# Transformer layer: time-modulated attention with bias and mask, then feed-forward network

A Trainium2 kernel in raw Bass, and a series of changes to it. Each change is traced through the code, then its result is given.

The kernel runs a setup block, an attention stage and a feed-forward stage, each with one instruction queue per engine, ordered by counting semaphores, which `Tally` wraps in the two stages. The attention stage walks 16 heads of 4 blocks, 64 slots a batch, through the modes `START`, `FIRST`, `MIDDLE`, `LAST` and `END`. In slot (j, i) the tensor engine scores head j + 1, runs projection fills into `ps_fill` and transposes block i of head j into `ps_probT`; the vector engine adds the bias and takes the maximum, the scalar engine takes `Exp`, and both copy blocks into `probT`. Each finished group of four heads is multiplied with `V` during the next group's first head, normalised through `rsumT` and stored to `ctx_dram` by the sync engine. `Tally.credit` in `START` supplies the counts that batch -1 would have left.

## The inputs

The reference program's inputs, by name, type and shape:

~~~text
x: float32 [16, 512, 512]
itok_B_34_63: int32 [16]
fside_Bx16xSxS_0: float32 [16, 16, 512, 512]
condB_theta: float32 [16]
condB_phi: float32 [16]
mask_Bx1xSxS_bk0: bool [16, 1, 512, 512]
L0_cond_W_ada: float32 [512, 1024]
L0_cond_b_ada: float32 [1024]
L0_cond_Wq: float32 [512, 512]
L0_cond_bq: float32 [512]
L0_cond_Wk: float32 [512, 512]
L0_cond_bk: float32 [512]
L0_cond_Wv: float32 [512, 512]
L0_cond_bv: float32 [512]
L0_cond_Wo: float32 [512, 512]
L0_cond_bo: float32 [512]
L0_cond_W1: float32 [512, 2048]
L0_cond_b1: float32 [2048]
L0_cond_W2: float32 [2048, 512]
L0_cond_b2: float32 [512]
L0_cond_g2: float32 [512]
L0_cond_beta2: float32 [512]
~~~

## The kernel

This version passes the check below. Parts that the changes do not touch are left out, as marked.

~~~python
import math
from contextlib import ExitStack
import numpy as np
import concourse.bass as bass
from concourse import mybir
from concourse.alu_op_type import AluOpType as ALU
F32 = mybir.dt.float32
F32R = mybir.dt.float32r
BF16 = mybir.dt.bfloat16
I32 = mybir.dt.int32
U8 = mybir.dt.uint8
ACT = mybir.ActivationFunctionType
P = 128
EPS = 1e-5
SIGMOID_RATE = 1.702
MASKED = -3.0e38
LOWEST = 3.0e38
ROUND = 12582912.0
TWO_PI_1 = 6.28125
TWO_PI_2 = float(np.float32(round((2 * math.pi - TWO_PI_1) * 2**20) / 2**20))
TWO_PI_3 = 2 * math.pi - TWO_PI_1 - TWO_PI_2
NUM_STEPS, RESCALE = 100.0, 4000.0
class Tally:
    def __init__(self, sem, per, unit=1):
        self.sem, self.per, self.unit = sem, per, unit
    def at(self, batch, index):
        return (batch + 1) * (self.per * self.unit) + (index + 1) * self.unit
    def wait(self, eng, batch, index):
        eng.wait_ge(self.sem, self.at(batch, index))
    def credit(self, eng, events):
        eng.sem_inc(self.sem, events * self.unit)
def layer_program(nc, x, steps, bias, theta, phi, mask, W_ada, b_ada, Wq, bq, Wk, bk, Wv, bv, Wo, bo,
                  W1, b1, W2, b2, g2, beta2, freqs, out):
    B, S, D = x.shape
    H = bias.shape[1]
    F = W1.shape[1]
    NT, NC = S // P, D // P
    assert (S, D, H, F % P) == (512, 512, 16, 0) and B > 2
    ctx_dram = nc.dram_tensor("context_t", (B, D, S), F32, kind="Internal").ap()
    k_dram = nc.dram_tensor("k_parts", (2, 2, P, S), F32, kind="Internal").ap()
    xmod_dram = nc.dram_tensor("modulated_t", (B, D, S), F32, kind="Internal").ap()
    whole = ExitStack()
    with whole:
        def keep(name, shape, dt=F32):
            return whole.enter_context(nc.sbuf_tensor(name, shape, dt))
# ... lines 46 to 54 left out
def setup_block(nc, steps, theta, phi, W_ada, b_ada, W_qkv, b_qkv, freqs, ident, mod, rot, half_pow, WH, WL, bqk,
                bv_rows):
    B = steps.shape[0]
    D = W_ada.shape[0]
    NC = D // P
    NE = 2 * NC
    HALF = NC // 2
    QSCALE = 1.0 / math.sqrt(32)
    PI_BELOW = 3.1415925
    with ExitStack() as local:
        def sb(name, shape, dt=F32):
            return local.enter_context(nc.sbuf_tensor(name, shape, dt))
        def sem(name):
            return local.enter_context(nc.semaphore(name))
        wada = sb("wada", [P, NC, 2 * D])
        wst = sb("wst", [P, 3, NC, D])
        NA = HALF + 2
# ... lines 72 to 81 left out
        ps = local.enter_context(nc.psum_tensor("ps_setup", [P, 512], F32))
# ... lines 83 to 85 left out
        with nc.Block() as block:
# ... lines 87 to 105 left out
            def _(pool):
                pool.memset(ident[:, :], 0.0).then_inc(pooled, 1)
                pool.memset(half_pow[:, :], -0.5).then_inc(pooled, 1)
                pool.wait_ge(pooled, 2)
                pool.affine_select(out=ident[:, :], in_=ident[:, :], compare_op=ALU.not_equal, fill=1.0, base=0,
                                   pattern=[[-1, P]], channel_multiplier=1).then_inc(pooled, 1)
            @block.vector
            def _(dve):
                dve.wait_ge(small_in, 16 * 6)
                dve.tensor_copy(tf[:, :], ti[:, :]).then_inc(made, 1)
                dve.wait_ge(made, 1)
                dve.tensor_scalar(tq[:, :], tf[:, :], 1.0 / NUM_STEPS, None, ALU.mult).then_inc(made, 1)
                dve.wait_ge(made, 2)
                dve.scalar_tensor_tensor(tr[:, :], tq[:, :], -64.0, tf[:, :], ALU.mult, ALU.add).then_inc(made, 1)
# ... lines 120 to 126 left out
                dve.wait_ge(made, 6)
                dve.tensor_scalar(tq[:, :], tq[:, :], RESCALE, None, ALU.mult).then_inc(made, 1)
                dve.wait_ge(made, 7)
                for half in range(2):
# ... lines 131 to 138 left out
                dve.wait_ge(made, 13)
                dve.tensor_scalar(turns[:, :, :], turns[:, :, :], ROUND, None, ALU.add).then_inc(made, 1)
                dve.wait_ge(made, 14)
                dve.tensor_scalar(turns[:, :, :], turns[:, :, :], -ROUND, None, ALU.add).then_inc(made, 1)
                for n, part in enumerate((TWO_PI_1, TWO_PI_2, TWO_PI_3)):
                    dve.wait_ge(made, 15 + n)
                    dve.scalar_tensor_tensor(ang[:, :, :], turns[:, :, :], -part, ang[:, :, :], ALU.mult, ALU.add)\
                        .then_inc(made, 1)
                dve.wait_ge(made, 18)
                dve.tensor_scalar(ang[:, NA:, :], ang[:, NA:, :], math.pi / 2, None, ALU.add).then_inc(made, 1)
                dve.wait_ge(made, 19)
                dve.tensor_scalar(ang[:, :, :], ang[:, :, :], PI_BELOW, -PI_BELOW, ALU.min, ALU.max)\
# ... lines 151 to 156 left out
                dve.wait_ge(made, 23)
                dve.tensor_scalar(silu2[:, :, :], silu2[:, :, :], 0.5, None, ALU.mult).then_inc(made, 1)
                dve.wait_ge(tab, 1)
                dve.wait_ge(late_in, 16 * 4)
# ... lines 161 to 164 left out
                dve.wait_ge(made, 25)
                dve.tensor_scalar(mod[:, 0, :, :], mod[:, 0, :, :], 1.0, None, ALU.add).then_inc(made, 1)
                dve.tensor_scalar(bqk[:, 0, :], bqk_in[:, 0, :], QSCALE, None, ALU.mult).then_inc(made, 1)
                dve.tensor_copy(bqk[:, 1, :], bqk_in[:, 1, :]).then_inc(made, 1)
                for n in range(3):
# ... lines 170 to 173 left out
            def _(act):
                act.wait_ge(made, 20)
                act.activation(trig[:, :, :], ang[:, :, :], ACT.Sin).then_inc(act_made, 1)
                act.wait_ge(act_made, 1)
                act.activation(trig_tanh[:, :, :], trig[:, :, :], ACT.Tanh, scale=0.5).then_inc(act_made, 1)
                act.wait_ge(w_in[0], 16)
                act.mul(wst[:, 0, :, :], wst[:, 0, :, :], QSCALE).then_inc(scaled, 1)
                act.wait_ge(scaled, 1)
                for n in range(3):
                    act.wait_ge(w_in[n], 16)
                    for c in range(NC):
                        act.activation(WH[n][:, c, :], wst[:, n, c, :], ACT.Copy).then_inc(scaled, 1)
            @block.tensor
            def _(pe):
                pe.wait_ge(wada_in, 16)
                pe.wait_ge(made, 24)
                for o in range(NE):
                    for c in range(NC):
                        e = c if c < HALF else NA + c - HALF
                        mm = pe.matmul(ps[:, o * B:(o + 1) * B], wada[:, c, o * P:(o + 1) * P], silu2[:, e, :],
                                       start=(c == 0), stop=(c == NC - 1))
                mm.then_inc(tab, 1)
def attention_stage(nc, stage, x, steps, bias, theta, phi, mask, W_ada, b_ada, W_qkv, b_qkv, freqs, ident, mod, rot,
                    half_pow, ctx_dram, xmod_dram, k_dram):
    B, S, D = x.shape
    H = bias.shape[1]
    HD = D // H
    NT = S // P
    NC = D // P
    GH = P // HD
    NG = H // GH
    def sb(name, shape, dt=F32):
        return stage.enter_context(nc.sbuf_tensor(name, shape, dt))
    def sem(name):
        return stage.enter_context(nc.semaphore(name))
    WH = [sb(f"w{n}_hi", [P, NC, D], F32R) for n in "qkv"]
    WL = [sb(f"w{n}_lo", [P, NC, D], F32R) for n in "qkv"]
# ... lines 211 to 215 left out
    XH = sb("x_hi", [P, NC, S], F32R)
    XL = sb("x_lo", [P, NC, S], F32R)
# ... lines 218 to 220 left out
    V = sb("v", [P, NT, D])
# ... lines 222 to 236 left out
    def bank(name, n=1):
        t = stage.enter_context(nc.psum_tensor(name, [P, n, 512], F32))
        return t
# ... lines 240 to 245 left out
    TL = H * NT
# ... lines 247 to 277 left out
    q_rows_in = [[Tally(sem(f"q_rows_in{i}_{h}"), NG // 2, 16 * 3) for h in range(GH)]
                 for i in range(2)]
    k_stored = Tally(sem("k_stored"), NG, 16 * 2)
    k_rows_in = [Tally(sem(f"k_rows_in{i}"), NG // 2, 16 * 3) for i in range(2)]
    ctx_out = [Tally(sem(f"ctx_out{i}"), NG // 2, 16) for i in range(2)]
    xmod_out = [Tally(sem(f"xmod_out{i}"), NC // 2, 16) for i in range(2)]
    UNITS = 3 * NC
    spread = [(0, 4, [("v", 0)]),
              (4, 6, [("v", 1), ("v", 2), ("v", 3)]),
              (10, 5, [("kq", 2)]),
              (20, 11, [("kq", 3)]),
              (32, 6, [("x", c) for c in range(NC)]),
              (40, 7, [("kq", 4)]),
              (51, 12, [("kq", 5)])]
    order = []
    units = {}
    for first, n, fs in spread:
        todo = []
        for kind, i in fs:
            for f in [(k, i) for k in kind]:
                order.append(f)
                todo += [(f, u) for u in range(1 if kind == "x" else UNITS)]
        for k, unit in enumerate(todo):
            units.setdefault(first + k * n // len(todo), []).append(unit)
    stack_at = {}
    for g in range(2, NG + 2):
        first = (g - 1) * GH * NT
        for n in range(3 * GH):
            stack_at.setdefault(first + n, []).append((("q", g), n // 3, n % 3))
        stack_at[first] = [(("k", g), "store", 0), (("k", g), "store", 1)] + stack_at[first]
        for r in range(3):
            stack_at[first + 4 + r].append((("k", g), "load", r))
    complete = {f: slot for slot in sorted(units) for f, _ in units[slot]}
    qk_order = [f for f in order if f[0] in "qk"]
    assert len(order) % 2 == 0 and len(qk_order) == 2 * NG
    START, FIRST, MIDDLE, LAST, END = "start", "first", "middle", "last", "end"
    WHOLE = (FIRST, MIDDLE, LAST)
    AHEAD = (START, FIRST, MIDDLE)
    def runs(mode, f):
        if mode in (FIRST, MIDDLE):
            return True
        ahead = f[0] == "x" or (f[0] in "qk" and f[1] >= NG)
        return ahead if mode == START else (not ahead if mode == LAST else False)
    def slots(mode):
        heads = range(3) if mode == END else range(H)
        return [(j, i) for j in heads for i in range(NT)]
    def completed_at(mode, j, i):
        return [f for f in order if complete[f] == NT * j + i and runs(mode, f)]
    def score_tile(mode, b, j, i):
        if j + 1 < H:
            return (b, j + 1, i) if mode in WHOLE else None
        return (b + 1, 0, i) if mode in AHEAD else None
    def copy_out(eng, parity, done, copy, mode, b, j, i):
        if i > 0 or j > 0:
            if mode not in WHOLE:
                return
            j, i = (j, i - 1) if i > 0 else (j - 1, NT - 1)
        else:
            if mode not in (MIDDLE, LAST, END):
                return
            b, j, i = b - 1, H - 1, NT - 1
        if i % 2 == parity:
            turned.wait(eng, b, NT * j + i)
            if j % GH == 0:
                pv_done.wait(eng, b, NT * (j // GH) + i)
            copy(probT[:, j % GH, i, :], ps_probT[:, i % 2, :]).then_inc(done.sem, 1)
    def group_before(mode, b, g):
        if mode == START or (mode, g) == (FIRST, 0) or (mode == END and g > 0):
            return None
        return (b - 1, NG - 1) if g == 0 else (b, g - 1)
    def group_of(f):
        n = f[1]
        return n // NG, n % NG, n % 2
    def batches(eng, body):
        body(START, -1)
        body(FIRST, 0)
        with eng.Fori(1, B - 1) as b:
            body(MIDDLE, b)
        body(LAST, B - 1)
        body(END, B)
    def rows_event(b, g):
        return (b - 1, 1) if g < 2 else (b, 0)
    def wait_rows(eng, mode, b, f):
        kind, n = f
        if mode == START and n == NG:
            return
        prev, pb = (n - 1, b) if n > 2 else (NG + 1, b - 1)
        if kind == "k":
            k_stored.wait(eng, pb, prev - 2)
        else:
            ahead, g, buf = group_of((kind, prev))
            for rows in q_rows_in[buf]:
                rows.wait(eng, *rows_event(pb + ahead, g))
    with nc.Block() as block:
        @block.sync
        def _(sp):
            def load_bias(b, u):
                h, half = u // 2, u % 2
                src = bias[bass.ds(b, 1), h, 2 * half * P:2 * (half + 1) * P, :].rearrange("o (t p) k -> p (o t) k", p=P)
                sp.dma_start(biasm[:, h % 2, 2 * half:2 * half + 2, :], src).then_inc(bias_in[u % 4].sem, 16)
            def load_x(b):
                sp.dma_start(xn[:, :, :], x[bass.ds(b, 1), :, :].rearrange("o (t p) d -> p (o t) d", p=P)).then_inc(x_in.sem, 16)
            def load_mask(b):
                sp.dma_start(mask_raw[:, :, :], mask[bass.ds(b, 1), 0, :, :].rearrange("o (t p) k -> p (o t) k", p=P)).then_inc(mask_in.sem, 16)
# ... lines 382 to 401 left out
            def body(mode, b):
# ... lines 403 to 417 left out
                for j, i in slots(mode):
                    t = score_tile(mode, b, j, i)
                    if t is not None and i % 2 == 1:
                        u = 2 * t[1] + i // 2 + 4
                        nb, nu = (t[0], u) if u < 2 * H else (t[0] + 1, u - 2 * H)
                        if not (mode == LAST and u >= 2 * H):
                            maxed.wait(sp, t[0], NT * t[1] + i)
                            load_bias(nb, nu)
                    for f, h, r in stack_at.get(NT * j + i, []):
                        if mode != END and runs(mode, f):
                            stack_rows(b, mode == START, f, h, r)
                    for f, h, r in stack_at.get(H * NT + NT * j + i, []):
                        if mode in WHOLE:
                            stack_rows(b - 1, mode == FIRST, f, h, r)
                    for f in completed_at(mode, j, i):
                        if f[0] == "x":
                            c = f[1]
                            xf_done.wait(sp, b, c)
                            sp.dma_start(xmod_dram[bass.ds(b + 1, 1), c * P:(c + 1) * P, :].rearrange("o p s -> p (o s)"),
                                         xf[:, c % 2, :]).then_inc(xmod_out[c % 2].sem, 16)
                    if (j, i) == (1, 0) and mode in (FIRST, MIDDLE):
                        xt_done.wait(sp, b - 1, NC - 1)
                        load_x(b + 1)
                        mask_ready.wait(sp, b, 0)
                        load_mask(b + 1)
                    g = j // GH
                    before = group_before(mode, b, g)
                    if (j % GH, i) == (2, 0) and before is not None:
                        ctx_done.wait(sp, b, g)
                        cb, cg = before
                        sp.dma_start(ctx_dram[bass.ds(cb, 1), cg * P:(cg + 1) * P, :].rearrange("o p s -> p (o s)"),
                                     rsumT[:, g % 2, :]).then_inc(ctx_out[g % 2].sem, 16)
                if mode == END:
                    ctx_out[0].wait(sp, B, 0)
                    ctx_out[1].wait(sp, B - 1, NG // 2 - 1)
                    for s in range(2):
                        xmod_out[s].wait(sp, B - 2, NC // 2 - 1)
            batches(sp, body)
        @block.gpsimd
        def _(pool):
            def body(mode, b):
                if mode == START:
# ... lines 460 to 462 left out
                    pool.tensor_tensor(rstd[:, :], var_eps[:, :], half_pow[:, :], ALU.pow).then_inc(pow_done.sem, 1)
                if mode in WHOLE:
                    mask_in.wait(pool, b - 1, 0)
                    masked.wait(pool, b - 1, TL // 2 - 1)
# ... lines 467 to 470 left out
                    for u in range(TL // 2):
                        if u == 12 and mode != LAST:
                            stats_done.wait(pool, b, 0)
                            pool.tensor_tensor(rstd[:, :], var_eps[:, :], half_pow[:, :], ALU.pow).then_inc(pow_done.sem, 1)
# ... lines 475 to 481 left out
        def _(pe):
            def wait_bank(mode, b, f):
                k = order.index(f) - 2
                if k < 0 and mode == START or k >= 0 and not runs(mode, order[k]):
                    return
                kind, n = order[k]
                ub = b if k >= 0 else b - 1
                if kind == "x":
                    xf_done.wait(pe, ub, n)
                elif kind == "v":
                    v_done.wait(pe, ub, n)
                else:
                    lo_done.wait(pe, ub, qk_order.index((kind, n)))
            def fill(mode, b, f, unit):
                kind, n = f
                ps = ps_fill[:, order.index(f) % 2, :]
                if unit == 0:
                    wait_bank(mode, b, f)
                if kind == "x":
                    if n == 0:
                        normed.wait(pe, b, NT - 1)
                    for t in range(NT):
                        mm = pe.transpose(ps[:, t * P:(t + 1) * P], xn[:, t, n * P:(n + 1) * P], ident[:, :])
                    mm.then_inc(xt_done.sem, 1)
                    return
                c, part = unit // 3, unit % 3
                if kind == "v":
                    cols = slice(n * P, (n + 1) * P)
                    left, right = (XH, XL, XH)[part][:, c, cols], (WH, WH, WL)[part][2][:, c, :]
                else:
                    q = "qk".index(kind)
                    _, g, _ = group_of(f)
                    cols = slice(g * P, (g + 1) * P)
                    if f == ("k", NG) and unit == 0:
                        xl_done.wait(pe, b, NC - 1)
                        xh_done.wait(pe, b, NC - 1)
                    left, right = (WH, WL, WH)[part][q][:, c, cols], (XH, XH, XL)[part][:, c, :]
                mm = pe.matmul(ps, left, right, start=(unit == 0), stop=(unit == UNITS - 1))
                if unit == UNITS - 1:
                    mm.then_inc(vproj_done.sem if kind == "v" else proj_done.sem, 1)
            def body(mode, b):
                if mode == START:
                    scored.credit(pe, TL)
                    turned.credit(pe, TL)
                    pv_done.credit(pe, NG * NT + NT)
                    proj_done.credit(pe, NG)
                    vproj_done.credit(pe, NT)
                    rt_done.credit(pe, NG + 1)
                for j, i in slots(mode):
                    g, h = j // GH, j % GH
                    before = group_before(mode, b, g)
                    if before is not None and h == 0:
                        pb, pg = before
                        ((outT_act if i % 2 == 0 else outT_dve)
                         .wait(pe, pb, 2 * (GH * pg + GH - 1) + i // 2))
                        if pg == 0:
# ... lines 538 to 540 left out
                        for hh in range(GH):
                            head = GH * pg + hh
                            mm = pe.matmul(ps_ctx[HD * hh:HD * (hh + 1), 0, :], V[:, i, HD * head:HD * (head + 1)],
                                           probT[:, hh, i, :], start=(i == 0), stop=(i == NT - 1),
                                           skip_group_check=True)
                        mm.then_inc(pv_done.sem, 1)
                    t = score_tile(mode, b, j, i)
                    if t is not None:
# ... lines 549 to 561 left out
                    def turn(blocks):
                        for tq in blocks:
                            mm = pe.transpose(ps_probT[:, i % 2, tq * P:(tq + 1) * P],
                                              prob[:, j % 2, tq, i * P:(i + 1) * P], ident[:, :])
                        return mm
                    def bank_free():
                        out = outT_act if i % 2 == 0 else outT_dve
                        if i >= 2:
                            out.wait(pe, b, 2 * j)
                        elif j > 0:
                            out.wait(pe, b, 2 * j - 1)
                        else:
                            out.wait(pe, b - 1, TL // 2 - 1)
                    fills = [unit for unit in units.get(NT * j + i, []) if mode != END and runs(mode, unit[0])]
                    early = len(fills) // 2 if i == 0 else len(fills)
                    for f, unit in fills[:early]:
                        fill(mode, b, f, unit)
                    if mode in WHOLE:
                        bank_free()
                        if i == 0:
                            exped.wait(pe, b, NT * j + NT - 2)
                            turn(range(NT - 1))
                    for f, unit in fills[early:]:
                        fill(mode, b, f, unit)
                    if mode in WHOLE:
                        if i == 0:
                            exped.wait(pe, b, NT * j + NT - 1)
                        turn((NT - 1,) if i == 0 else range(NT)).then_inc(turned.sem, 1)
                    if h == 1 and i == 0 and before is not None:
                        wide_done.wait(pe, b, g)
                        if g == 0:
# ... lines 593 to 601 left out
        def _(act):
            def body(mode, b):
                if mode == START:
                    exped.credit(act, TL)
                    outT_act.credit(act, TL // 2)
                    hi_done.credit(act, NG)
                    rt_out.credit(act, NG + 1)
                for j, i in slots(mode):
                    g, h = j // GH, j % GH
                    copy_out(act, 0, outT_act, lambda o, ps: act.activation(o, ps, ACT.Copy), mode, b, j, i)
                    t = score_tile(mode, b, j, i)
                    if t is not None:
                        tb, tj, ti = t
                        maxed.wait(act, tb, NT * tj + ti)
                        e = act.activation(prob[:, tj % 2, ti, :], prob[:, tj % 2, ti, :], ACT.Exp,
                                           bias=negmax[:, tj % 2, ti:ti + 1], scale=-1.0,
                                           accum_out=sums[:, (tj // GH) % 2, ti, tj % GH:tj % GH + 1])
                        e.then_inc(exped.sem, 1)
                    for f in completed_at(mode, j, i):
                        kind, n = f
                        ps = ps_fill[:, order.index(f) % 2, :]
                        if kind == "x":
                            xt_done.wait(act, b, n)
                            if n == 0:
                                mod_done.wait(act, b, 0)
                            if n >= 2:
                                xl_done.wait(act, b, n - 2)
                                xh_done.wait(act, b, n - 2)
                                xmod_out[n % 2].wait(act, b, 0)
                            elif mode != START:
                                xl_done.wait(act, b - 1, n + 2)
                                xh_done.wait(act, b - 1, n + 2)
                                xmod_out[n % 2].wait(act, b - 1, 1)
                            act.activation(xf[:, n % 2, :], ps, ACT.Identity, bias=mod_now[:, 1, n:n + 1],
                                           scale=mod_now[:, 0, n:n + 1]).then_inc(xf_done.sem, 1)
                            xf_done.wait(act, b, n)
                            if n == 0 and mode != START:
                                proj_done.wait(act, b, NG - 1)
                                vproj_done.wait(act, b, NT - 1)
                            act.activation(XH[:, n, :], xf[:, n % 2, :], ACT.Copy).then_inc(xh_done.sem, 1)
                        elif kind in "qk":
                            q = "qk".index(kind)
                            m = qk_order.index(f)
                            _, gg, buf = group_of(f)
                            proj_done.wait(act, b, m)
                            wait_rows(act, mode, b, f)
                            act.activation(hi[q][:, :], ps, ACT.Identity, bias=bqk[:, q, gg:gg + 1])\
                                .then_inc(hi_done.sem, 1)
                    if h == 1 and i == 1 and group_before(mode, b, g) is not None:
                        rt_done.wait(act, b, g)
                        ctx_out[g % 2].wait(act, b - 1 if g < 2 else b, NG // 2 - 1 if g < 2 else 0)
                        act.activation(rsumT[:, g % 2, :], ps_rsum[:, 0, :], ACT.Copy).then_inc(rt_out.sem, 1)
            batches(act, body)
        @block.vector
        def _(dve):
            def norm(mode, b, slot):
                if slot in range(12, 12 + NT):
                    t = slot - 12
                    if t == 0:
                        x_in.wait(dve, b, 0)
                    dve.bn_stats(stats[:, t, :], xn[:, t, :]).then_inc(dve_step, 1)
                if slot == 16:
                    dve.wait_ge(dve_step, steps_at(b, NT))
                    dve.sem_inc(dve_waited, 1)
                    for t in range(NT):
                        dve.bn_aggr(mean_var[:, t, :], stats[:, t, :]).then_inc(dve_step, 1)
                    dve.wait_ge(dve_step, steps_at(b, 2 * NT))
                    dve.tensor_scalar(var_eps[:, :], mean_var[:, :, 1], EPS, None, ALU.add).then_inc(stats_done.sem, 1)
                if slot in range(24, 24 + NT):
                    t = slot - 24
                    if t == 0:
                        pow_done.wait(dve, b, 0)
                    dve.tensor_scalar(xn[:, t, :], xn[:, t, :], mean_var[:, t, 0:1], rstd[:, t:t + 1],
                                      ALU.subtract, ALU.mult).then_inc(normed.sem, 1)
                if slot == 28:
                    if mode != START:
                        xf_done.wait(dve, b - 1, NC - 1)
                    dve.tensor_copy(mod_now[:, :, :], mod[:, :, :, bass.ds(b + 1, 1)].rearrange("p a c o -> p a (c o)"))\
                        .then_inc(mod_done.sem, 1)
            def steps_at(b, n):
                return (b + 1) * (2 * NT) + n
            def body(mode, b):
                if mode == START:
                    maxed.credit(dve, TL)
                    outT_dve.credit(dve, TL // 2)
                    lo_done.credit(dve, NG)
                    v_done.credit(dve, NT)
                    wide_done.credit(dve, NG + 1)
                    rsum_done.credit(dve, NG + 1)
                    ctx_done.credit(dve, NG + 1)
                for j, i in slots(mode):
                    g, h = j // GH, j % GH
                    if mode in AHEAD:
                        norm(mode, b, NT * j + i)
                    copy_out(dve, 1, outT_dve, dve.tensor_copy, mode, b, j, i)
                    t = score_tile(mode, b, j, i)
                    if t is not None:
                        tb, tj, ti = t
                        n = NT * tj + ti
                        scored.wait(dve, tb, n)
                        masked.wait(dve, tb, n // 2)
                        if ti == 0:
                            if tj >= 2:
                                turned.wait(dve, tb, NT * (tj - 2) + NT - 1)
                            else:
                                turned.wait(dve, tb - 1, NT * (tj + H - 2) + NT - 1)
                        dve.sem_inc(dve_waited, 1)
                        dve.tensor_tensor_reduce(prob[:, tj % 2, ti, :], ps_score[:, n % 2, :], biasm[:, tj % 2, ti, :],
                                                 -1.0, LOWEST, ALU.add, ALU.min,
                                                 negmax[:, tj % 2, ti:ti + 1]).then_inc(maxed.sem, 1)
                    for f in ([f for f in completed_at(mode, j, i) if f[0] == "v"]
                              + [f for f in completed_at(mode, j, i - 1) if f[0] in "kq"]
                              + [f for f in completed_at(mode, j, i - 2) if f[0] == "x"]):
                        kind, n = f
                        ps = ps_fill[:, order.index(f) % 2, :]
                        if kind == "x":
                            xh_done.wait(dve, b, n)
                            dve.tensor_tensor(XL[:, n, :], xf[:, n % 2, :], XH[:, n, :].bitcast(F32), ALU.subtract)\
                                .then_inc(xl_done.sem, 1)
                        elif kind == "v":
                            vproj_done.wait(dve, b, n)
                            pv_done.wait(dve, b, n)
                            dve.tensor_tensor(V[:, n, :], ps, bv_rows[:, :], ALU.add).then_inc(v_done.sem, 1)
                        else:
                            q = "qk".index(kind)
                            _, gg, _ = group_of(f)
                            hi_done.wait(dve, b, qk_order.index(f))
                            dve.scalar_tensor_tensor(lo[q][:, :], ps, bqk[:, q, gg:gg + 1], hi[q][:, :].bitcast(F32),
                                                     ALU.add, ALU.subtract).then_inc(lo_done.sem, 1)
                    before = group_before(mode, b, g)
                    if before is not None:
                        if h == 0 and i == 1:
                            pb, pg = before
                            exped.wait(dve, pb, NT * GH * (pg + 1) - 1)
                            dve.reciprocal(rsum[:, :, :], sums[:, pg % 2, :, :]).then_inc(rsum_done.sem, 1)
                        if h == 0 and i == 2:
                            rsum_done.wait(dve, b, g)
                            rt_done.wait(dve, b - 1 if g == 0 else b, NG - 1 if g == 0 else g - 1)
                            dve.tensor_copy(rsum_wide[:, :, :, :],
                                            rsum[:, :, :].unsqueeze(3).broadcast_to([P, NT, GH, HD]))\
                                .then_inc(wide_done.sem, 1)
                        if h == 1 and i == 3:
                            pv_done.wait(dve, b, NT * g + NT - 1)
                            rt_out.wait(dve, b, g)
                            dve.tensor_tensor(rsumT[:, g % 2, :], ps_ctx[:, 0, :], rsumT[:, g % 2, :], ALU.mult)\
                                .then_inc(ctx_done.sem, 1)
            batches(dve, body)
def load_ffn_block(nc, W1, b1, W2, b2, g2, beta2, Wo, bo, W1H, W1L, W2H, W2L, wo, b1_all, b1_half, bo_col, b2_rows):
    D, F = W1.shape
    NC, NF = D // P, F // P
    with ExitStack() as local:
        def sb(name, shape, dt=F32):
            return local.enter_context(nc.sbuf_tensor(name, shape, dt))
        def sem(name):
            return local.enter_context(nc.semaphore(name))
# ... lines 757 to 760 left out
        ps = local.enter_context(nc.psum_tensor("ps_load", [P, 512], F32))
# ... lines 762 to 765 left out
        Q = NF // 4
        with nc.Block() as block:
# ... lines 768 to 783 left out
            def _(act):
                act.wait_ge(cols_in, 64)
                for c in range(NC):
                    act.wait_ge(w1_in[c], 16)
                    act.activation(W1H[:, c, :], w1[:, c, :], ACT.Copy, scale=g2_col[:, c:c + 1]).then_inc(w1_hi, 1)
                for f in range(NF):
                    q = f // Q
                    if f % Q == 0:
                        act.wait_ge(w2_in[q % 2], 16 * (q // 2 + 1))
                    act.activation(W2H[:, f, :], w2[q % 2][:, f % Q, :], ACT.Copy).then_inc(w2_hi, 1)
            @block.vector
            def _(dve):
# ... lines 796 to 800 left out
                dve.wait_ge(shifted, 1)
                dve.tensor_tensor(b1_all[:, :], b1_in[:, :], ps[:, 0:NF], ALU.add).then_inc(b1_sum, 1)
                dve.wait_ge(b1_sum, 1)
                dve.tensor_scalar(b1_half[:, :], b1_all[:, :], SIGMOID_RATE / 2, None, ALU.mult)
# ... lines 805 to 810 left out
            def _(pe):
                pe.wait_ge(cols_in, 64)
                for c in range(NC):
                    pe.wait_ge(w1_in[c], 16)
                for f in range(NF):
                    for c in range(NC):
                        mm = pe.matmul(ps[:, f:f + 1], w1[:, c, f * P:(f + 1) * P], beta2_col[:, c:c + 1],
                                       start=(c == 0), stop=(c == NC - 1))
                mm.then_inc(shifted, 1)
def ffn_stage(nc, stage, W1, b1, W2, b2, g2, beta2, Wo, bo, ident, rot, half_pow, ctx_dram, xmod_dram, out):
    B, S, D = out.shape
    F = W1.shape[1]
    NT, NC, NF = S // P, D // P, F // P
    assert B % 2 == 0
    def sb(name, shape, dt=F32):
        return stage.enter_context(nc.sbuf_tensor(name, shape, dt))
    def sem(name):
        return stage.enter_context(nc.semaphore(name))
# ... lines 829 to 837 left out
    HH, HL = (sb(f"h_{n}", [P, NC, S], F32R) for n in ("hi", "lo"))
# ... lines 839 to 841 left out
    GHI, GLO = (sb(f"g_{n}", [P, 2, S], F32R) for n in ("hi", "lo"))
# ... lines 843 to 848 left out
    ps_y = stage.enter_context(nc.psum_tensor("ps_y", [P, 2, 512], F32))
    ps_h = stage.enter_context(nc.psum_tensor("ps_h", [P, 2, 512], F32))
    ps_out = stage.enter_context(nc.psum_tensor("ps_out", [P, NT, 512], F32))
# ... lines 852 to 876 left out
    START, FIRST, MIDDLE, LAST, END = "start", "first", "middle", "last", "end"
    WHOLE = (FIRST, MIDDLE, LAST)
    AHEAD = (START, FIRST, MIDDLE)
    LAG = 2
# ... lines 881 to 883 left out
    h_at = {NF - 1: (0, 1), NF: (2,), NF + 1: (3,)}
    def batches(eng, body):
        body(START, -1, 1)
        body(FIRST, 0, 0)
        with eng.Fori(0, (B - 2) // 2) as i:
            body(MIDDLE, i * 2 + 1, 1)
            body(MIDDLE, i * 2 + 2, 0)
        body(LAST, B - 1, 1)
        body(END, B, 0)
    with nc.Block() as block:
# ... lines 894 to 918 left out
            def wait_ps_y(mode, b, k):
                k -= 2
                if k < 0:
                    if mode != START:
                        hl_done.wait(pe, b - 1, NC + k)
                elif k < 4:
                    yT_done.wait(pe, b, k)
                elif k < 8:
                    z_done.wait(pe, b, k - 4)
                else:
                    hl_done.wait(pe, b, k - 8)
# ... lines 930 to 984 left out
        def _(act):
            def body(mode, b, par):
# ... lines 987 to 989 left out
                for f in range(NF + LAG):
                    if mode in WHOLE and f < NF:
# ... lines 992 to 997 left out
                        g_done.wait(act, b, f)
                        act.activation(GHI[:, f % 2, :], g[:, :], ACT.Copy).then_inc(ghi_done.sem, 1)
                    if mode in AHEAD and f in h_at:
                        for c in h_at[f]:
                            zT_done.wait(act, b, c)
                            act.activation(HH[:, c, :], ps_y[:, c % 2, :], ACT.Copy).then_inc(hh_done.sem, 1)
            batches(act, body)
        @block.gpsimd
# ... lines 1006 to 1098 left out
_INS = ['x', 'itok_B_34_63', 'fside_Bx16xSxS_0', 'condB_theta', 'condB_phi', 'mask_Bx1xSxS_bk0', 'L0_cond_W_ada',
# ... lines 1100 to 1102 left out
def arrays_of(inputs):
    arrays = {}
    for name in _INS:
        a = np.ascontiguousarray(inputs[name])
        arrays[name] = a.view(np.int32) if a.dtype == np.bool_ else a
    half = arrays['x'].shape[2] // 2
    exponents = np.arange(half, dtype=np.float32) * np.float32(-math.log(10000.0) / (half - 1))
    arrays['freqs'] = np.exp(exponents.astype(np.float64)).astype(np.float32)
    return arrays
def kernel(**inputs):
    import concourse.bacc as _bacc
    from concourse.bass_utils import run_bass_kernel_spmd as _run
    nc = _bacc.Bacc("TRN2", target_bir_lowering=False, num_devices=1)
    arrays, args = {}, []
    for name, a in arrays_of(inputs).items():
        arrays[f"in_{name}_dram"] = a
        args.append(nc.dram_tensor(f"in_{name}_dram", a.shape, mybir.dt.from_np(a.dtype), kind="ExternalInput").ap())
    out = nc.dram_tensor("out_0_dram", inputs['x'].shape, F32, kind="ExternalOutput").ap()
    layer_program(nc, *args, out)
    return _run(nc, [arrays], core_ids=[0]).results[0]["out_0_dram"]
~~~

## The check

Each version is built for the chip and then run in the instruction-level simulator with its race detector on. The run must end, and the outputs must be finite and agree with the reference within bounds. A version can fail by a data race (a PSUM bank conflict among them), a semaphore race, a deadlock, NaN or inf, wrong values, a read of memory that it has not written, or a refusal by the build. The simulator fills memory that was never written with NaN and refuses most reads of bytes that still belong to an earlier tile.

## Change 1, to the kernel above

~~~diff
--- before.py
+++ after.py
@@ -284,19 +284,19 @@
     UNITS = 3 * NC
     spread = [(0, 4, [("v", 0)]),
               (4, 6, [("v", 1), ("v", 2), ("v", 3)]),
-              (10, 5, [("kq", 2)]),
-              (20, 11, [("kq", 3)]),
+              (10, 5, [("qk", 2)]),
+              (20, 11, [("qk", 3)]),
               (32, 6, [("x", c) for c in range(NC)]),
-              (40, 7, [("kq", 4)]),
-              (51, 12, [("kq", 5)])]
+              (40, 7, [("qk", 4)]),
+              (51, 12, [("qk", 5)])]
     order = []
     units = {}
     for first, n, fs in spread:
         todo = []
         for kind, i in fs:
-            for f in [(k, i) for k in kind]:
-                order.append(f)
-                todo += [(f, u) for u in range(1 if kind == "x" else UNITS)]
+            members = [(k, i) for k in kind]
+            order += members
+            todo += [(f, u) for u in range(1 if kind == "x" else UNITS) for f in members]
         for k, unit in enumerate(todo):
             units.setdefault(first + k * n // len(todo), []).append(unit)
     stack_at = {}
@@ -442,7 +442,7 @@
                         load_mask(b + 1)
                     g = j // GH
                     before = group_before(mode, b, g)
-                    if (j % GH, i) == (2, 0) and before is not None:
+                    if (j % GH, i) == (1, 3) and before is not None:
                         ctx_done.wait(sp, b, g)
                         cb, cg = before
                         sp.dma_start(ctx_dram[bass.ds(cb, 1), cg * P:(cg + 1) * P, :].rearrange("o p s -> p (o s)"),
@@ -512,7 +512,7 @@
                     q = "qk".index(kind)
                     _, g, _ = group_of(f)
                     cols = slice(g * P, (g + 1) * P)
-                    if f == ("k", NG) and unit == 0:
+                    if f == ("q", NG) and unit == 0:
                         xl_done.wait(pe, b, NC - 1)
                         xh_done.wait(pe, b, NC - 1)
                     left, right = (WH, WL, WH)[part][q][:, c, cols], (XH, XH, XL)[part][:, c, :]
@@ -608,7 +608,6 @@
                     rt_out.credit(act, NG + 1)
                 for j, i in slots(mode):
                     g, h = j // GH, j % GH
-                    copy_out(act, 0, outT_act, lambda o, ps: act.activation(o, ps, ACT.Copy), mode, b, j, i)
                     t = score_tile(mode, b, j, i)
                     if t is not None:
                         tb, tj, ti = t
@@ -617,6 +616,11 @@
                                            bias=negmax[:, tj % 2, ti:ti + 1], scale=-1.0,
                                            accum_out=sums[:, (tj // GH) % 2, ti, tj % GH:tj % GH + 1])
                         e.then_inc(exped.sem, 1)
+                    if mode in WHOLE and i % 2 == 0:
+                        turned.wait(act, b, NT * j + i)
+                        if h == 0:
+                            pv_done.wait(act, b, NT * g + i)
+                        act.activation(probT[:, h, i, :], ps_probT[:, i % 2, :], ACT.Copy).then_inc(outT_act.sem, 1)
                     for f in completed_at(mode, j, i):
                         kind, n = f
                         ps = ps_fill[:, order.index(f) % 2, :]
@@ -693,7 +697,6 @@
                     g, h = j // GH, j % GH
                     if mode in AHEAD:
                         norm(mode, b, NT * j + i)
-                    copy_out(dve, 1, outT_dve, dve.tensor_copy, mode, b, j, i)
                     t = score_tile(mode, b, j, i)
                     if t is not None:
                         tb, tj, ti = t
@@ -709,9 +712,13 @@
                         dve.tensor_tensor_reduce(prob[:, tj % 2, ti, :], ps_score[:, n % 2, :], biasm[:, tj % 2, ti, :],
                                                  -1.0, LOWEST, ALU.add, ALU.min,
                                                  negmax[:, tj % 2, ti:ti + 1]).then_inc(maxed.sem, 1)
+                    if mode in WHOLE and i % 2 == 1:
+                        turned.wait(dve, b, NT * j + i)
+                        if h == 0:
+                            pv_done.wait(dve, b, NT * g + i)
+                        dve.tensor_copy(probT[:, h, i, :], ps_probT[:, i % 2, :]).then_inc(outT_dve.sem, 1)
                     for f in ([f for f in completed_at(mode, j, i) if f[0] == "v"]
-                              + [f for f in completed_at(mode, j, i - 1) if f[0] in "kq"]
-                              + [f for f in completed_at(mode, j, i - 2) if f[0] == "x"]):
+                              + [f for f in completed_at(mode, j, i - 1) if f[0] != "v"]):
                         kind, n = f
                         ps = ps_fill[:, order.index(f) % 2, :]
                         if kind == "x":
@@ -734,13 +741,12 @@
                             pb, pg = before
                             exped.wait(dve, pb, NT * GH * (pg + 1) - 1)
                             dve.reciprocal(rsum[:, :, :], sums[:, pg % 2, :, :]).then_inc(rsum_done.sem, 1)
-                        if h == 0 and i == 2:
                             rsum_done.wait(dve, b, g)
                             rt_done.wait(dve, b - 1 if g == 0 else b, NG - 1 if g == 0 else g - 1)
                             dve.tensor_copy(rsum_wide[:, :, :, :],
                                             rsum[:, :, :].unsqueeze(3).broadcast_to([P, NT, GH, HD]))\
                                 .then_inc(wide_done.sem, 1)
-                        if h == 1 and i == 3:
+                        if h == 1 and i == 2:
                             pv_done.wait(dve, b, NT * g + NT - 1)
                             rt_out.wait(dve, b, g)
                             dve.tensor_tensor(rsumT[:, g % 2, :], ps_ctx[:, 0, :], rsumT[:, g % 2, :], ALU.mult)\
~~~

The change interleaves the `q` and `k` fills unit by unit, drops the one-slot delay of the `probT` copies, and moves several vector and context-store steps to earlier slots. Two things are to be checked: whether the waits on `turned`, `lo_done` and `outT_act` form no cycle across engines in the new order, and whether the wait at `("q", NG)` precedes every read of `XH` and `XL` it must guard.

In slot s both copying engines do their score work first and wait on `turned` for s afterwards. The tensor engine's increment for s needs `exped` up to `NT * j + NT - 1`, made in scalar slot (j - 1, 3), the copy of slot s - 2 in `bank_free`, and in `wait_bank` the fill two places back in `order`. Each pair now ends in slots 14, 30, 46, 62, so `lo_done` rises in vector slots 15, 31, 47, 63. The fills that need it start at 20, at 32 and 33, at 51, and at 0 and 4 of the next batch. Slot 10 needs `v` 2 and 3 from 7 and 9; slot 40 needs `x` 2 and 3 from 35 and 36. Each of these tensor-engine waits points to an earlier slot, and the context steps keep their order, `wide_done` in vector slot (0, 1), `rt_out` in scalar slot (1, 1), the multiply in (1, 2) and the store in (1, 3), so no circle forms.

`XH` is written in scalar slots 32, 33, 35, 36 and `XL` in vector slots 33, 34, 36, 37. The first matmul on the new values is `("q", 4)` unit 0, first in `todo` at slot 40, ahead of `("k", 4)`. Its two waits ask for index `NC - 1`, so all four columns are ready for every read behind them.

Verdict: it passes the check.

Result: the version passed the check.

## Change 2, on top of change 1

~~~diff
--- before.py
+++ after.py
@@ -319,7 +319,7 @@
         ahead = f[0] == "x" or (f[0] in "qk" and f[1] >= NG)
         return ahead if mode == START else (not ahead if mode == LAST else False)
     def slots(mode):
-        heads = range(3) if mode == END else range(H)
+        heads = range(2) if mode == END else range(H)
         return [(j, i) for j in heads for i in range(NT)]
     def completed_at(mode, j, i):
         return [f for f in order if complete[f] == NT * j + i and runs(mode, f)]
@@ -327,20 +327,6 @@
         if j + 1 < H:
             return (b, j + 1, i) if mode in WHOLE else None
         return (b + 1, 0, i) if mode in AHEAD else None
-    def copy_out(eng, parity, done, copy, mode, b, j, i):
-        if i > 0 or j > 0:
-            if mode not in WHOLE:
-                return
-            j, i = (j, i - 1) if i > 0 else (j - 1, NT - 1)
-        else:
-            if mode not in (MIDDLE, LAST, END):
-                return
-            b, j, i = b - 1, H - 1, NT - 1
-        if i % 2 == parity:
-            turned.wait(eng, b, NT * j + i)
-            if j % GH == 0:
-                pv_done.wait(eng, b, NT * (j // GH) + i)
-            copy(probT[:, j % GH, i, :], ps_probT[:, i % 2, :]).then_inc(done.sem, 1)
     def group_before(mode, b, g):
         if mode == START or (mode, g) == (FIRST, 0) or (mode == END and g > 0):
             return None
~~~

The change shortens the `END` pass from three heads to two and deletes the function `copy_out`. Two things are to be checked: whether every step that `END` owes the last group, up to its `ctx_dram` store and the `ctx_out` waits, falls in heads 0 and 1, and whether no engine still calls `copy_out`.

For `END` at batch B, `group_before` returns `(B - 1, 3)` for g = 0. The tensor engine multiplies in slots (0, 0) to (0, 3). The vector engine makes `rsum` and `rsum_wide` in (0, 1); the tensor engine takes `wide_done` in (1, 0); the scalar engine copies to `rsumT` in (1, 1); the vector engine multiplies and raises `ctx_done` in (1, 2), where `pv_done` index 3 is already due from (0, 3). The sync engine stores in (1, 3), the last slot of `range(2)`.

That store is event 0 of batch B on `ctx_out[0]`, the one `ctx_out[0].wait(sp, B, 0)` asks for. `ctx_out[1]` ends with event (B - 1, 1), the store of g = 3 in `LAST`. In head 2 `score_tile` gives None, `runs` is False for `END`, and no group step has `j % GH` equal to 2, so nothing owed is cut.

The calls of `copy_out` stood in the scalar and vector bodies. In the version it starts from, both hold inline copies under `mode in WHOLE`, each in its own slot, so block 63 of the last batch is copied in `LAST`. The deleted name has no user there.

Verdict: it passes the check.

Result: the version passed the check.

## Change 3, on top of change 2

~~~diff
--- before.py
+++ after.py
@@ -428,7 +428,7 @@
                         load_mask(b + 1)
                     g = j // GH
                     before = group_before(mode, b, g)
-                    if (j % GH, i) == (1, 3) and before is not None:
+                    if (j % GH, i) == (2, 0) and before is not None:
                         ctx_done.wait(sp, b, g)
                         cb, cg = before
                         sp.dma_start(ctx_dram[bass.ds(cb, 1), cg * P:(cg + 1) * P, :].rearrange("o p s -> p (o s)"),
~~~

The change moves the issue of the `ctx_dram` store from slot `(1, 3)` of each group to slot `(2, 0)`. Two things are to be checked: whether `slots(mode)` yields slot `(2, 0)` in every mode where `group_before` returns a group to store, and whether `ctx_out[0].wait(sp, B, 0)` receives all the increments it counts.

In the version it starts from, `slots` gives `END` the heads `range(2)`, so j is 0 or 1. The store now asks for `(j % GH, i) == (2, 0)`. In `FIRST`, `MIDDLE` and `LAST` j runs to 15 and the slot comes at heads 2, 6, 10 and 14; `START` has no group to store. In `END`, `group_before` returns `(B - 1, 3)` for g = 0, yet `j % GH` never reaches 2. The store of the last group is never issued, although the vector engine raises `ctx_done` for it in slot (1, 2).

`ctx_out` counts `NG // 2` = 2 events a batch of 16 each. Its parity 0 ends with event (B - 1, 1), the store at head 10 of `LAST`, at (B + 1) * 32. After the loop, `ctx_out[0].wait(sp, B, 0)` asks for (B + 1) * 32 + 16, one store more.

The missing increment could come only from the sync queue itself, in an `END` slot that its loop does not yield. The sync engine parks for good in `END`, the other engines finish their bodies and wait for it at the end of the block, and the run deadlocks.

Verdict: it deadlocks.

Result: the version deadlocked.

~~~text
DeadlockException: Deadlock detected!
simulate(): machine quiescent with 5 timeline(s) still parked — deadlock:
  The program has branches, so an instruction said to be still to come may never run.
  Core 0: SP is stuck at I-1043 (EventSemaphore, just after kernel.py:434): ctx_out0 (Sem158) is 544 and must be >= 560. Everything found on this core that adds to it has run; SP I-1023 (DMACopy, kernel.py:434) is the last in program order.
  Core 0: PE is stuck at I-6581 (EventSemaphore, just after kernel.py:583): barrier_Pool_Activation_PE_DVE_SP_release (Sem97) is 0 and must be >= 1. PL I-6588 (EventSemaphore) would add 4, but comes 1 instruction after I-6587, where PL is stuck; 2 more instructions would add to it.
[cut]
~~~

## Change 4, to the kernel above

~~~diff
--- before.py
+++ after.py
@@ -608,7 +608,6 @@
                     rt_out.credit(act, NG + 1)
                 for j, i in slots(mode):
                     g, h = j // GH, j % GH
-                    copy_out(act, 0, outT_act, lambda o, ps: act.activation(o, ps, ACT.Copy), mode, b, j, i)
                     t = score_tile(mode, b, j, i)
                     if t is not None:
                         tb, tj, ti = t
@@ -617,6 +616,11 @@
                                            bias=negmax[:, tj % 2, ti:ti + 1], scale=-1.0,
                                            accum_out=sums[:, (tj // GH) % 2, ti, tj % GH:tj % GH + 1])
                         e.then_inc(exped.sem, 1)
+                    if mode in WHOLE and i % 2 == 0:
+                        turned.wait(act, b, NT * j + i)
+                        if h == 0:
+                            pv_done.wait(act, b, NT * g + i)
+                        act.activation(probT[:, h, i, :], ps_probT[:, i % 2, :], ACT.Copy).then_inc(outT_act.sem, 1)
                     for f in completed_at(mode, j, i):
                         kind, n = f
                         ps = ps_fill[:, order.index(f) % 2, :]
~~~

The change makes the scalar engine copy each even block into `probT` in its own slot, after `Exp`, while the vector engine's copies keep their one-slot delay. Two things are to be checked: whether the tensor engine reaches each `turned` increment without needing scalar work queued behind that wait, and whether `outT_act` and `pv_done` still order every reuse of `ps_probT` and `probT`.

In slot s the scalar engine does `Exp` for head j + 1, then waits on `turned` for s, then serves completed fills. For that increment the tensor engine needs `exped` up to `NT * j + NT - 1`, made in scalar slot (j - 1, 3), the copy of slot s - 2, and the `wait_bank` of fills started in s. Those reach back: `("k", 2)` at 10 to `v` 2 at 7, `("k", 3)` at 20 to vector slot 13, `("x", 1)` at 33 to 31, `("k", 4)` at 40 to 35, `("q", 5)` at 57 to 47. None needs scalar work of slot s or later.

Even blocks use bank 0 of `ps_probT`. `bank_free` waits for `outT_act` event 2j at i = 2 and 2j - 1 at i = 0, the copy two slots earlier. At h = 0 the copy into `probT` waits for `pv_done` at `NT * g + i`, attached to the last of four matmuls; the Trainium skill's TensorE page says matmuls complete in program order, so the old group has been read. The matmuls in turn wait for the last head's copy, event `2 * (GH * pg + GH - 1) + i // 2`.

Verdict: it passes the check.

Result: the version passed the check.

## Change 5, to the kernel above

~~~diff
--- before.py
+++ after.py
@@ -328,15 +328,7 @@
             return (b, j + 1, i) if mode in WHOLE else None
         return (b + 1, 0, i) if mode in AHEAD else None
     def copy_out(eng, parity, done, copy, mode, b, j, i):
-        if i > 0 or j > 0:
-            if mode not in WHOLE:
-                return
-            j, i = (j, i - 1) if i > 0 else (j - 1, NT - 1)
-        else:
-            if mode not in (MIDDLE, LAST, END):
-                return
-            b, j, i = b - 1, H - 1, NT - 1
-        if i % 2 == parity:
+        if mode in WHOLE and i % 2 == parity:
             turned.wait(eng, b, NT * j + i)
             if j % GH == 0:
                 pv_done.wait(eng, b, NT * (j // GH) + i)
@@ -693,7 +685,12 @@
                     g, h = j // GH, j % GH
                     if mode in AHEAD:
                         norm(mode, b, NT * j + i)
-                    copy_out(dve, 1, outT_dve, dve.tensor_copy, mode, b, j, i)
+                    if i > 0:
+                        copy_out(dve, 1, outT_dve, dve.tensor_copy, mode, b, j, i - 1)
+                    elif j > 0:
+                        copy_out(dve, 1, outT_dve, dve.tensor_copy, mode, b, j - 1, NT - 1)
+                    elif mode != FIRST:
+                        copy_out(dve, 1, outT_dve, dve.tensor_copy, MIDDLE if mode == END else mode, b - 1, H - 1, NT - 1)
                     t = score_tile(mode, b, j, i)
                     if t is not None:
                         tb, tj, ti = t
~~~

The change makes `copy_out` act on the slot it is given, so the scalar engine copies in the current slot before `Exp`, while the vector engine passes the preceding slot. Two things are to be checked: whether the scalar wait on `turned` ahead of `Exp` closes no cycle through `exped`, and whether the vector calls copy each odd block exactly once across batch and mode boundaries.

The scalar engine now waits on `turned` for slot (j, i) ahead of the `Exp` of head j + 1. The tensor engine raises `turned` there after `exped` index `NT * j + NT - 1` at most: head j, whose last `Exp` ran in scalar slot (j - 1, 3). It also needs the copy of slot s - 2 and fill results at least two slots old; the nearest are `("x", 1)` at slot 33, freed by `lo_done` in vector slot 31, and `("k", 4)` at slot 40, whose `xl_done` comes in vector slot 38. At h = 0 `pv_done` comes from matmuls that await the preceding head's copies. The `Exp` behind the wait feeds only head j + 1, so no circle passes through it.

For the vector engine, block (j, 1) is copied in slot (j, 2) and block (j, 3) in (j + 1, 0). At slot (0, 0), `START` passes its own mode and copies nothing, `FIRST` is excluded, and `MIDDLE` and `LAST` copy (b - 1, 15, 3). `END` passes `MIDDLE` only at (0, 0), for batch B - 1; its other calls fail `mode in WHOLE`. Each batch thus adds 32 to `outT_dve`, in block order, and event 31 of batch B - 1 precedes the matmul of `END` slot (0, 3).

Verdict: it passes the check.

Result: the version passed the check.

## Change 6, to the kernel above

~~~diff
--- before.py
+++ after.py
@@ -442,7 +442,7 @@
                         load_mask(b + 1)
                     g = j // GH
                     before = group_before(mode, b, g)
-                    if (j % GH, i) == (2, 0) and before is not None:
+                    if (j % GH, i) == (1, 3) and before is not None:
                         ctx_done.wait(sp, b, g)
                         cb, cg = before
                         sp.dma_start(ctx_dram[bass.ds(cb, 1), cg * P:(cg + 1) * P, :].rearrange("o p s -> p (o s)"),
~~~

The change moves the issue of the `ctx_dram` store from slot `(2, 0)` of each group to slot `(1, 3)`. Two things are to be checked: whether the vector engine can reach its `ctx_done` increment in slot `(1, 3)` without any transfer that the sync engine issues after that wait, and whether `ctx_done.wait(sp, b, g)` orders the store after the multiply into `rsumT`.

In slot (1, 3) of a group the vector engine waits for `scored` and `masked` of head j + 1, for `pv_done` at `NT * g + NT - 1` from tensor slot (0, 3), and for `rt_out` from scalar slot (1, 1); in group 0 it also waits for `vproj_done` and `pv_done` at index 2, for the fill `("v", 2)` that completes there. The sync engine's `u = 2 * t[1] + i // 2 + 4` loads bias for head j + 3, so head j + 1 was served two heads ago. In the loop body `load_bias` and `stack_rows` of slot (1, 3) stand above the new wait. Behind it come bias for later heads and the row loads of local slots 8 to 11, which belong to the next group, first scored in local slot 12. The vector engine at local slot 7 needs none of them.

The multiply into `rsumT[:, g % 2, :]` carries the `ctx_done` increment. The credit of `NG + 1` = 5 covers batch -1 and the empty group 0 of batch 0; with four a batch, the wait for (0, 1) asks for 6, the first real multiply, and each later wait for its own. The store therefore reads a finished slice. `END` walks heads 0 to 2, so (1, 3) is reached and `ctx_out[0]` gets its last event.

Verdict: it passes the check.

Result: the version passed the check.

## Change 7, on top of change 2

~~~diff
--- before.py
+++ after.py
@@ -498,7 +498,7 @@
                     q = "qk".index(kind)
                     _, g, _ = group_of(f)
                     cols = slice(g * P, (g + 1) * P)
-                    if f == ("q", NG) and unit == 0:
+                    if f == ("k", NG) and unit == 0:
                         xl_done.wait(pe, b, NC - 1)
                         xh_done.wait(pe, b, NC - 1)
                     left, right = (WH, WL, WH)[part][q][:, c, cols], (XH, XH, XL)[part][:, c, :]
~~~

The change moves the tensor engine's wait on `xl_done` and `xh_done` from unit 0 of `("q", NG)` to unit 0 of `("k", NG)`. Two things are to be checked: whether every matmul issued before the new wait reads only parts of `XH` already ordered through `wait_bank` and `xf_done`, and whether the interleaved `todo` order places all reads of `XL` after it.

In the version it starts from, `todo` at slot 40 begins `("q", 4)` unit 0, `("k", 4)` unit 0, `("q", 4)` unit 1. Only the first is issued ahead of the moved wait. Its part is 0 and c is 0, so it reads `XH[:, 0, :]` alone. `("q", 4)` is entry 12 of `order`, so `wait_bank` takes entry 10, `("x", 2)`, and waits on `xf_done` for index 2. The scalar engine computes that `xf` only after `xh_done.wait(act, b, n - 2)`, which for n = 2 is index 0, the write of `XH[:, 0, :]`. The chain from that write to the matmul is closed by semaphores, in `START` as well, where `runs` is True for `x`.

In the `q` and `k` fills `XL` is read when part is 2. The earliest such unit is `("q", 4)` unit 2, position 4 of `todo`, in slot 41; the wait sits at position 1, in front of the matmul of `("k", 4)` unit 0. It asks for `xl_done` and `xh_done` at `NC - 1`, so all four columns of both buffers are complete for it and every unit behind it. Those counts rise by vector slot 37 and scalar slot 36, before slot 40, so the wait closes no circle.

Verdict: it passes the check.

Result: the version passed the check.
